# Gated delta-rule attention layer followed by a ternary-weight feed-forward block

A Trainium2 kernel in raw Bass, and a series of changes to it. Each change is traced through the code, then its result is given.

The kernel runs three phases, `setup`, `attention` and `feed_forward`, each a block with one instruction program per engine. In `attention` every engine runs a `step` function of its own, unrolled at both ends and held in a `Fori` loop of `BODY` = 8 steps between them; each stage works on tile `step + lag`, so 128 tiles of 32 tokens for 4 batches flow through a software pipeline. The scalar engine normalises the rows and evaluates exponentials, the pool forms statistics, keys and masks, the vector engine solves a triangular system per head, and the tensor engine does the products. Most buffers are rings of 2, 4 or 8 slots indexed by the tile number. Named semaphores, waited on with counts derived from the tile number, are what orders the engines.

## The inputs

The reference program's inputs, by name, type and shape:

~~~text
L0_attn_x: float32 [4, 4096, 512]
L0_attn_Wv: float32 [512, 512]
L0_attn_Wo: float32 [512, 512]
L0_attn_Wg: float32 [16, 512]
L0_attn_Wb: float32 [16, 512]
L0_ffn_weight: float32 [512, 512]
L0_ffn_ln_gamma: float32 [512]
L0_ffn_ln_beta: float32 [512]
~~~

## The kernel

This version passes the check below. Parts that the changes do not touch are left out, as marked.

~~~python
from contextlib import ExitStack
import concourse.bass as bass
from concourse import mybir
ALU = mybir.AluOpType
ACT = mybir.ActivationFunctionType
AX_X = mybir.AxisListType.X
F32 = mybir.dt.float32
F16 = mybir.dt.float16
I32 = mybir.dt.int32
RMAX = bass.bass_isa.ReduceOp.max
RADD = bass.bass_isa.ReduceOp.add
P = 128
B, T, D, H = 4, 4096, 512, 16
HD = D // H
C = P // B
KB = D // P
NT = T // C
BODY = 8
HALF = C // 2
LN_EPS = 1e-5
FFN_LN_EPS = 1e-3
QB, Q_EPS = 128.0, 1e-5
NORM2_MIN = 1e-24
LN_SHIFT = 40
G = 4
NG = NT // G
PARTS3 = ((0, 0), (0, 1), (1, 0))
def setup(nc, io, k):
    with ExitStack() as ctx:
        def sb(name, shape, dt=F32):
            return ctx.enter_context(nc.sbuf_tensor(name, shape, dt))
        def sem(name):
            return ctx.enter_context(nc.semaphore(name))
# ... lines 34 to 37 left out
        wt_g = sb("wt_g", [P, KB, 2 * H])
        top = sb("top", [P, 4])
        top_all = sb("top_all", [P, 4])
        top_floor = sb("top_floor", [P, 4])
        pow2 = sb("pow2", [P, 4])
        unit = sb("unit", [P, 4])
        down = sb("down", [P, 4])
        attn_down = sb("attn_down", [P, 1])
        thr = sb("thr", [P, 2])
        above = sb("above", [P, KB, D])
        below = sb("below", [P, KB, D])
        banks = [ctx.enter_context(nc.psum_tensor(f"sbank{i}", [P, D], F32)) for i in range(2)]
        names = ("v", "o", "g", "f")
        loaded = {n: sem(f"w_loaded_{n}") for n in names + ("rows", "bc")}
        ident_s, mask_s, pad_s = sem("ident_s"), sem("mask_s"), sem("pad_s")
        top_s, all_s, scale_s, thr_s = sem("top_s"), sem("all_s"), sem("scale_s"), sem("thr_s")
        turned, scaled, hi_s, lo_s = sem("turned"), sem("scaled"), sem("hi_s"), sem("lo_s")
        cmp_s, wq_s, rows_s = sem("cmp_s"), sem("wq_s"), sem("rows_s")
        turns = [(n, kb) for n in ("v", "o") for kb in range(KB)]
        block = ctx.enter_context(nc.Block())
        @block.sync
        def _(sp):
            for n, src in (("v", io["Wv"]), ("o", io["Wo"]), ("f", io["Wf"])):
                sp.dma_start(raw[n][:, :, :], src.rearrange("(k p) n -> p k n", p=P)).then_inc(loaded[n], 16)
            sp.dma_start(raw_g[0:H, :], io["Wb"]).then_inc(loaded["g"], 16)
            sp.dma_start(raw_g[H:2 * H, :], io["Wg"]).then_inc(loaded["g"], 16)
            sp.dma_start(gb_rows[0:KB, :], io["gamma"].rearrange("(k p) -> k p", p=P)).then_inc(loaded["rows"], 16)
            sp.dma_start(gb_rows[KB:2 * KB, :], io["beta"].rearrange("(k p) -> k p", p=P)).then_inc(loaded["rows"], 16)
            for dst, src in ((k["gamma_bc"], io["gamma"]), (k["beta_bc"], io["beta"])):
                sp.dma_start(dst[:, :], src.rearrange("(a n) -> a n", a=1).to_broadcast([P, D])).then_inc(loaded["bc"], 16)
            sp.wait_ge(loaded["bc"], 32)
        @block.gpsimd
        def _(pool):
            pool.memset(k["ident"][:, :], 0.0).then_inc(ident_s, 1)
            pool.memset(k["neg_mask"][:, :], -1.0).then_inc(mask_s, 1)
            pool.memset(k["neg_half"][:, :], -0.5)
            pool.memset(k["minus_one"][:, :], -1.0)
            pool.memset(k["mean_scales"][:, 0:1], -1.0 / D)
            pool.memset(k["mean_scales"][:, 1:2], -1.0 / D ** 1.5)
            pool.memset(k["ln_eps"][:, :], LN_EPS)
            pool.memset(k["z_gain"][:, :], 1.0 + FFN_LN_EPS)
            pool.memset(k["z_eps"][:, :], LN_EPS * FFN_LN_EPS)
            pool.memset(k["rn_bias"][:, :], LN_SHIFT / 2 * 0.6931471805599453)
            pool.wait_ge(ident_s, 1)
            pool.affine_select(out=k["ident"][:, :], in_=k["ident"][:, :], compare_op=ALU.not_equal, fill=1.0,
                               base=0, pattern=[[-1, P]], channel_multiplier=1).then_inc(ident_s, 1)
            pool.wait_ge(ident_s, 2)
            pool.wait_ge(mask_s, 1)
            for b in range(B):
                m = k["neg_mask"][C * b:C * b + C, :]
                pool.affine_select(out=m, in_=m, compare_op=ALU.is_gt, fill=0.0, base=0,
                                   pattern=[[1, C]], channel_multiplier=-1).then_inc(mask_s, 1)
# ... lines 90 to 114 left out
        def _(act):
            act.wait_ge(scale_s, 4)
            for n, (name, kb) in enumerate(turns):
                act.wait_ge(turned, n + 1)
                c = names.index(name)
                nc.scalar.activation(wt[name][:, kb, :], banks[n % 2][:, :], ACT.Identity,
                                     scale=down[:, c:c + 1]).then_inc(scaled, 1)
            act.wait_ge(turned, len(turns) + 1)
            nc.scalar.activation(wt_g[:, :, :].rearrange("p k n -> p (k n)"), banks[0][:, 0:KB * 2 * H], ACT.Identity,
                                 scale=down[:, 2:3]).then_inc(scaled, 1)
            act.wait_ge(turned, len(turns) + 2)
            nc.scalar.activation(k["gb_cols"][:, :], banks[1][:, 0:2 * KB], ACT.Copy).then_inc(rows_s, 1)
            act.wait_ge(rows_s, 1)
        @block.vector
        def _(dve):
# ... lines 130 to 135 left out
            dve.wait_ge(loaded["g"], 32)
            dve.tensor_reduce(top[0:2 * H, 2:3], raw_g[:, :], AX_X, ALU.max, apply_absolute_value=True).then_inc(top_s, 2)
            dve.wait_ge(loaded["f"], 16)
            dve.tensor_reduce(top[:, 3:4], raw["f"][:, :, :].rearrange("p k n -> p (k n)"), AX_X, ALU.add,
                              apply_absolute_value=True).then_inc(top_s, 1)
            dve.wait_ge(all_s, 2)
            dve.tensor_scalar(top_floor[:, :], top_all[:, :], 1e-30, None, ALU.max).then_inc(scale_s, 1)
            dve.wait_ge(scale_s, 1)
            dve.tensor_scalar(pow2[:, :].bitcast(I32), top_floor[:, :].bitcast(I32), 0x7F800000, None,
                              ALU.bitwise_and).then_inc(scale_s, 1)
            dve.wait_ge(scale_s, 2)
            dve.tensor_scalar(unit[:, :], pow2[:, :], 2.0, None, ALU.mult).then_inc(scale_s, 1)
            dve.wait_ge(scale_s, 3)
            dve.reciprocal(down[:, :], unit[:, :]).then_inc(scale_s, 1)
            dve.wait_ge(scale_s, 4)
            dve.tensor_tensor(attn_down[:, :], down[:, 0:1], down[:, 1:2], ALU.mult).then_inc(scale_s, 1)
# ... lines 152 to 154 left out
            dve.tensor_scalar(k["gate_unit"][:, :], unit[:, 2:3], -1.0, None, ALU.mult)
            dve.tensor_scalar(k["w_mean"][:, :], top_all[:, 3:4], 1.0 / (D * D), None, ALU.mult).then_inc(thr_s, 1)
            dve.wait_ge(thr_s, 1)
            dve.tensor_scalar(thr[:, 0:1], k["w_mean"][:, :], Q_EPS, 0.5, ALU.add, ALU.mult).then_inc(thr_s, 1)
            dve.tensor_scalar(thr[:, 1:2], k["w_mean"][:, :], Q_EPS, -0.5, ALU.add, ALU.mult).then_inc(thr_s, 1)
            dve.wait_ge(thr_s, 3)
            dve.tensor_scalar(above[:, :, :], raw["f"][:, :, :], thr[:, 0:1], None, ALU.is_gt).then_inc(cmp_s, 1)
            dve.tensor_scalar(below[:, :, :], raw["f"][:, :, :], thr[:, 1:2], None, ALU.is_lt).then_inc(cmp_s, 1)
            dve.wait_ge(cmp_s, 2)
            dve.tensor_tensor(k["wq"][:, :, :], above[:, :, :], below[:, :, :], ALU.subtract).then_inc(wq_s, 1)
# ... lines 165 to 169 left out
                dve.wait_ge(hi_s, n + 1)
                dve.tensor_tensor(parts[:, 1, :, :], full[:, :, :], parts[:, 0, :, :], ALU.subtract).then_inc(lo_s, 1)
            dve.wait_ge(lo_s, 3)
            dve.wait_ge(wq_s, 1)
LAG_LOAD = 12
LAG_STATS = 11
LAG_VAR = 10
LAG_XHAT = 9
LAG_TURN = 9
LAG_NORM = 8
LAG_V = 7
LAG_GRAM = 6
LAG_OUT = -1
LAG_Y = -2
LAG_RES = -3
LAG_STATS2 = -4
LAG_Z = -5
LAG_XN = -6
LAG_MAX = -7
FIRST, LAST = -LAG_LOAD, NT - 1 - LAG_MAX
def attention(nc, io, k):
    with ExitStack() as ctx:
        def sb(name, shape, dt=F32):
            return ctx.enter_context(nc.sbuf_tensor(name, shape, dt))
        def bank(name):
            return ctx.enter_context(nc.psum_tensor(name, [P, D], F32))
        def sem(name):
            return ctx.enter_context(nc.semaphore(name))
        x_in = sb("x_in", [P, 4, D])
        x_res = sb("x_res", [P, 4, D])
        ln_sum = sb("ln_sum", [P, 2])
        ln_mean = sb("ln_mean", [P, 4, 2])
        ln_var = sb("ln_var", [P, 2])
        ln_sc = sb("ln_sc", [P, 2, 4])
        unread = {(n, m): sb(f"unread_{n}_{m}", [P, D]) for n in ("ln", "y", "z") for m in ("sum", "var")}
        x_hat = sb("x_hat", [P, 4, D])
        x_sq = sb("x_sq", [P, 2, D])
        xt = sb("xt", [P, 4, 2, KB, P], F16)
        ss = sb("ss", [P, 2, H])
        ss_raw = sb("ss_raw", [P, H])
        ss_ln = sb("ss_ln", [P, H])
        rn0 = sb("rn0", [P, 2, H])
        rn_t = sb("rn_t", [P, 2, H])
        rn = sb("rn", [P, 2, H])
        val = sb("val", [P, 8, D])
        g_exp = sb("g_exp", [P, 2, 2 * H])
        g_den = sb("g_den", [P, 2 * H])
        gates = sb("gates", [P, 8, 2 * H])
        gate = sb("gate", [P, 8, H])
        key = sb("key", [P, 2, D])
        key_t = sb("key_t", [P, 8, H, C])
        key_b = sb("key_b", [P, 8, D])
        b_mask = sb("b_mask", [P, 2, H, C])
        m_t = sb("m_t", [P, 2, H, C])
        sys = sb("sys", [P, 2, C, C])
        t_t = sb("t_t", [P, 2, 2, H, C])
# ... lines 226 to 247 left out
        most = (HALF - 1) * HALF
        prod = ps_elim[:, 0:2 * most].rearrange("p (r n) -> p r n", r=2)
        x_loaded = [sem(f"x_loaded{i}") for i in range(4)]
        res_loaded = [sem(f"res_loaded{i}") for i in range(4)]
        x1_stored = [sem(f"x1_stored{i}") for i in range(4)]
        gate_done = [sem(f"gate_done{i}") for i in range(8)]
        elim_prod = [sem(f"elim_prod{i}") for i in range(2)]
        elim_done = [sem(f"elim_done{i}") for i in range(2)]
        names = """first_gate ln_sums ln_mean ln_var ln_veps ln_rstd ln_scale xhat_done sq_done xt_psum xt_hi xt_lo
            ss_sum ss_done ln_done rn0_done rn_sq rn_half rn_done v_psum g_psum v_done gexp_done gden_done gates_done gate_moved
            key_done keyt_done keyb_done bmask_done gram_psum mt_done
            sys_done diag_done tt_done
            pred_psum rhs_done err_psum err_done s_psum state_done
            pred_done o_done ot_psum ot_hi ot_lo y_psum
            y_sums y_mean y_var y_veps y_rstd y_scale shift_done x1_done
            z_sums z_mean z_var z_gain z_veps z_rstd z_scale z_done z_kept xng_done xn_done max_done""".split()
        s = {n: sem(n) for n in names}
        def spread(a):
            return a.unsqueeze(2).to_broadcast([P, H, HD])
        def heads(a):
            return a.rearrange("p (h e) -> p h e", h=H)
        def on(base, step, lag):
            n = times(base, BODY, step + lag)
            return n, (step + lag) % BODY, not isinstance(n, int) or 0 <= n < NT
        def upto(count):
            return min(count, NT) if isinstance(count, int) else count
        def times(base, many, more):
            return more if base is None else base * many + more
        def wait(eng, semaphore, count):
            if not isinstance(count, int) or count > 0:
                eng.wait_ge(semaphore, count)
        def quads(base, step, lag):
            return times(base, BODY // 4, (step + lag) // 4)
        def eights(base, step, lag):
            return times(base, BODY // 8, (step + lag) // 8)
        def run(eng, step):
            turns = (NT - LAG_LOAD) // BODY
            for j in range(FIRST, BODY):
                step(None, j)
            with eng.Fori(1, turns) as base:
                for i in range(BODY):
                    step(base, i)
            for j in range(turns * BODY, LAST + 1):
                step(None, j)
        def later(l, part):
            def at(ring):
                return xt[:, ring % 4, part, :, :].rearrange("p k (b t) -> p k b t", b=B)
            return (at(l + 3)[:, :, :, C - 1:C], at(l)[:, :, :, 0:C - 1],
                    ps_xt[:, :].rearrange("p (k b t) -> p k b t", k=KB, b=B))
        block = ctx.enter_context(nc.Block())
        def rows(t, base, step, lag):
            return t[:, bass.ds(times(base, BODY * C, (step + lag) * C), C), :]
        def tile(t, ring):
            return t[:, ring, :]
        @block.sync
        def _(sp):
            def step(base, j):
                n, l, live = on(base, j, LAG_LOAD)
                if live:
                    wait(sp, s["xhat_done"], n - 3)
                    wait(sp, s["sq_done"], n - 3)
                    wait(sp, s["ln_sums"], n - 3)
                    sp.dma_start(tile(x_in, l % 4), rows(io["x"], base, j, LAG_LOAD)).then_inc(x_loaded[l % 4], 16)
                n, l, live = on(base, j, LAG_GRAM)
                if live:
                    wait(sp, s["gates_done"], n + 1)
                    sp.dma_start(gate[1:P, l, :], gates[0:P - 1, l, H:2 * H]).then_inc(s["gate_moved"], 16)
                    wait(sp, s["gate_moved"], n * 16 + 16)
                    if isinstance(n, int) and n == 0:
                        sp.wait_ge(s["first_gate"], 1)
                    sp.dma_start(gate[0:P:C, l, :], gates[C - 1:P:C, (l - 1) % 8, H:2 * H]).then_inc(gate_done[l], 16)
                n, l, live = on(base, j, 0)
                if live:
# ... lines 321 to 331 left out
        def _(pool):
            pool.memset(state[:, 0, :], 0.0).then_inc(s["state_done"], 1)
            pool.memset(gates[:, BODY - 1, :], 0.0).then_inc(s["first_gate"], 1)
            def step(base, j):
                n, l, live = on(base, j, LAG_RES)
# ... lines 337 to 342 left out
                if live:
                    wait(pool, s["ln_var"], n + 1)
                    wait(pool, s["sq_done"], n - 1)
                    sc = ln_sc[:, l % 2, :]
                    pool.tensor_tensor(sc[:, 2:3], ln_var[:, l % 2:l % 2 + 1], k["ln_eps"][:, :], ALU.add).then_inc(s["ln_veps"], 1)
                    wait(pool, s["ln_veps"], n + 1)
                    pool.tensor_tensor(sc[:, 0:1], sc[:, 2:3], k["neg_half"][:, :], ALU.pow).then_inc(s["ln_rstd"], 1)
                    wait(pool, s["ln_rstd"], n + 1)
                    pool.tensor_tensor(sc[:, 1:2], ln_mean[:, l % 4, 0:1], sc[:, 0:1], ALU.mult).then_inc(s["ln_scale"], 1)
# ... lines 352 to 364 left out
                if live:
                    wait(pool, s["gates_done"], n + 1)
                    wait(pool, s["mt_done"], n - 1)
                    wait(pool, s["s_psum"], n - 7)
                    beta = gates[:, l, 0:H]
                    pool.tensor_tensor(b_mask[:, l % 2, :, :], spread(beta),
                                       k["neg_mask"][:, :].unsqueeze(1).to_broadcast([P, H, C]), ALU.mult).then_inc(s["bmask_done"], 1)
                    pool.tensor_tensor(heads(key_b[:, l, :]), heads(key[:, l % 2, :]), spread(beta),
                                       ALU.mult).then_inc(s["keyb_done"], 1)
                n, l, live = on(base, j, LAG_RES)
                if live:
                    wait(pool, s["y_var"], n + 1)
                    wait(pool, s["x1_done"], n - 1)
                    sc = y_sc[:, l % 2, :]
                    pool.tensor_tensor(sc[:, 2:3], y_var[:, l % 2:l % 2 + 1], k["attn_eps"][:, :], ALU.add).then_inc(s["y_veps"], 1)
                    wait(pool, s["y_veps"], n + 1)
                    pool.tensor_tensor(sc[:, 0:1], sc[:, 2:3], k["neg_half"][:, :], ALU.pow).then_inc(s["y_rstd"], 1)
                    wait(pool, s["y_rstd"], n + 1)
                    pool.tensor_tensor(sc[:, 1:2], y_mean[:, l % 4, 0:1], sc[:, 0:1], ALU.mult).then_inc(s["y_scale"], 1)
                n, l, live = on(base, j, LAG_V)
                if live:
                    wait(pool, s["rn_done"], n + 1)
                    wait(pool, s["keyt_done"], n - 1)
                    wait(pool, s["keyb_done"], n - 1)
                    pool.tensor_tensor(heads(key[:, l % 2, :]), heads(x_hat[:, l % 4, :]), spread(rn[:, l % 2, :]),
                                       ALU.mult).then_inc(s["key_done"], 1)
                n, l, live = on(base, j, LAG_Z)
                if live:
                    wait(pool, s["z_var"], n + 1)
                    wait(pool, s["z_done"], n - 1)
                    sc = z_sc[:, l % 2, :]
                    pool.tensor_tensor(sc[:, 2:3], z_var[:, l % 2:l % 2 + 1], k["z_gain"][:, :], ALU.mult).then_inc(s["z_gain"], 1)
                    wait(pool, s["z_gain"], n + 1)
                    pool.tensor_tensor(sc[:, 3:4], sc[:, 2:3], k["z_eps"][:, :], ALU.add).then_inc(s["z_veps"], 1)
                    wait(pool, s["z_veps"], n + 1)
                    pool.tensor_tensor(sc[:, 0:1], sc[:, 3:4], k["neg_half"][:, :], ALU.pow).then_inc(s["z_rstd"], 1)
                    wait(pool, s["z_rstd"], n + 1)
                    pool.tensor_tensor(sc[:, 1:2], z_mean[:, l % 4, 0:1], sc[:, 0:1], ALU.mult).then_inc(s["z_scale"], 1)
# ... lines 403 to 405 left out
                if live:
# ... lines 407 to 410 left out
                    wait(pool, s["max_done"], n - 1)
                    pool.tensor_tensor(xn[:, l % 2, :], xn_g[:, :], k["beta_bc"][:, :], ALU.add).then_inc(s["xn_done"], 1)
                n, l, live = on(base, j, 0)
                if live:
# ... lines 415 to 424 left out
        def _(act):
            def step(base, j):
# ... lines 427 to 469 left out
                if live:
                    wait(act, s["ln_scale"], n + 1)
                    act.wait_ge(x_loaded[l % 4], quads(base, j, LAG_XHAT) * 16 + 16)
                    wait(act, s["xt_psum"], n - 3)
                    wait(act, s["key_done"], n - 3)
                    sc = ln_sc[:, l % 2, :]
                    nc.scalar.activation(x_hat[:, l % 4, :], x_in[:, l % 4, :], ACT.Identity,
                                         scale=sc[:, 0:1], bias=sc[:, 1:2]).then_inc(s["xhat_done"], 1)
                    wait(act, s["ss_sum"], n - 1)
                    nc.scalar.activation(x_sq[:, l % 2, :], x_in[:, l % 4, :], ACT.Square,
                                         scale=sc[:, 0:1], bias=sc[:, 1:2]).then_inc(s["sq_done"], 1)
                n, l, live = on(base, j, LAG_NORM)
                if live:
                    wait(act, s["ss_done"], n + 1)
                    wait(act, s["rn0_done"], n)
                    nc.scalar.activation(ss_ln[:, :], ss[:, l % 2, :], ACT.Ln, scale=float(2 ** LN_SHIFT)).then_inc(s["ln_done"], 1)
                    wait(act, s["ln_done"], n + 1)
                    wait(act, s["rn_done"], n - 1)
                    nc.scalar.activation(rn0[:, l % 2, :], ss_ln[:, :], ACT.Exp, scale=-0.5,
                                         bias=k["rn_bias"][:, 0:1]).then_inc(s["rn0_done"], 1)
                n, l, live = on(base, j, LAG_RES)
                if live:
                    act.wait_ge(res_loaded[l % 4], quads(base, j, LAG_RES) * 16 + 16)
                    wait(act, s["x1_done"], n - 1)
                    wait(act, s["y_scale"], n + 1)
                    nc.scalar.activation(x_shift[:, l % 2, :], x_res[:, l % 4, :], ACT.Identity,
                                         bias=y_sc[:, l % 2, 1:2]).then_inc(s["shift_done"], 1)
                n, l, live = on(base, j, LAG_Z)
                if live:
# ... lines 499 to 502 left out
                    nc.scalar.activation(z[:, l % 2, :], x1[:, l % 4, :], ACT.Identity,
                                         scale=sc[:, 0:1], bias=sc[:, 1:2]).then_inc(s["z_done"], 1)
                n, l, live = on(base, j, LAG_V)
                if live:
                    wait(act, s["v_psum"], n + 1)
                    wait(act, s["o_done"], n - 7)
                    wait(act, s["rhs_done"], n - 7)
                    nc.scalar.activation(val[:, l, :], ps_v[:, :], ACT.Copy).then_inc(s["v_done"], 1)
                n, l, live = on(base, j, 0)
                if live:
# ... lines 513 to 523 left out
                if live:
                    wait(act, s["xt_psum"], n + 1)
                    wait(act, s["g_psum"], n - 3)
                    last, most, src = later(l, 0)
                    nc.scalar.activation(last, src[:, :, :, 0:1], ACT.Copy)
                    nc.scalar.activation(most, src[:, :, :, 1:C], ACT.Copy).then_inc(s["xt_hi"], 1)
                n, l, live = on(base, j, LAG_V)
                if live:
                    wait(act, s["g_psum"], n + 1)
                    wait(act, s["gden_done"], n - 1)
                    nc.scalar.activation(g_exp[:, l % 2, :], ps_g[:, 0:2 * H], ACT.Exp,
                                         scale=k["gate_unit"][:, 0:1]).then_inc(s["gexp_done"], 1)
                n, l, live = on(base, j, 0)
                if live:
                    wait(act, s["s_psum"], n + 1)
                    wait(act, s["pred_psum"], n)
                    nc.scalar.activation(state[:, (l + 1) % 2, :], ps_s[:, :], ACT.Copy).then_inc(s["state_done"], 1)
            nc.scalar.preload_act_table_set("natural_log_exp_and_others")
            run(act, step)
        @block.vector
        def _(dve):
            def pair(base, j, ahead):
                q = j // 2 + ahead
                return times(base, BODY // 2, q), base is not None or 0 <= q < NT // 2, q % 2, times(base, BODY // 4, q // 2)
            def systems(base, j):
                q, live, r, _ = pair(base, j, 2)
                if live and j % 2 == 0:
                    wait(dve, s["mt_done"], q * 2 + 2)
                    wait(dve, s["tt_done"], q - 1)
                    dve.transpose(sys[:, r, :, :], m_t[:, :, :, :].rearrange("p a h i -> p i (a h)")).then_inc(s["sys_done"], 1)
            def diagonal(base, j):
                q, live, r, _ = pair(base, j, 2)
                if live and j % 2 == 0:
                    dve.wait_ge(s["sys_done"], q + 1)
                    flat = sys[:, r, :, :].rearrange("p i k -> p (i k)")
                    dve.memset(flat[:, 0:C * C:C + 1], 1.0).then_inc(s["diag_done"], 1)
            def solve(base, j, part):
                lo, hi = (1, 8) if j % 2 == 0 else (8, HALF)
                mine = range(lo + (hi - lo) * part // 3, lo + (hi - lo) * (part + 1) // 3)
                for c in mine:
                    old, young = (pair(base, j, 1), c + HALF - 1), (pair(base, j, 2), c)
                    for (q, live, r, before), c in (old, young):
                        if not live:
                            continue
                        shape = [P, C - 1 - c, c]
                        tmp = prod[:, r, 0:(C - 1 - c) * c].rearrange("p (i k) -> p i k", k=c)
                        if c == 1:
                            dve.wait_ge(s["diag_done"], q + 1)
                        else:
                            dve.wait_ge(elim_done[r], before * (C - 2) + (c - 1))
                        dve.tensor_tensor(tmp, sys[:, r, c + 1:C, c:c + 1].to_broadcast(shape),
                                          sys[:, r, c:c + 1, 0:c].to_broadcast(shape), ALU.mult).then_inc(elim_prod[r], 1)
                    for (q, live, r, before), c in (old, young):
                        if not live:
                            continue
                        dst = sys[:, r, c + 1:C, 0:c]
                        tmp = prod[:, r, 0:(C - 1 - c) * c].rearrange("p (i k) -> p i k", k=c)
                        dve.wait_ge(elim_prod[r], before * (C - 2) + c)
                        dve.tensor_tensor(dst, dst, tmp, ALU.add).then_inc(elim_done[r], 1)
            def solved(base, j):
                q, live, r, before = pair(base, j, 1)
                if live and j % 2 == 1:
                    dve.wait_ge(elim_done[r], before * (C - 2) + (C - 2))
                    wait(dve, s["err_psum"], q * 2 - 2)
                    dve.transpose(t_t[:, r, :, :, :].rearrange("p a h i -> p i (a h)"), sys[:, r, :, :]).then_inc(s["tt_done"], 1)
            def step(base, j):
                n, l, live = on(base, j, 0)
                if live:
                    wait(dve, s["pred_psum"], n + 1)
                    wait(dve, s["v_done"], n + 1)
                    wait(dve, s["err_psum"], n - 1)
                    dve.tensor_tensor(rhs[:, l % 2, :], val[:, l, :], ps_chain[:, :], ALU.subtract).then_inc(s["rhs_done"], 1)
                systems(base, j)
                diagonal(base, j)
                solve(base, j, 0)
                n, l, live = on(base, j, LAG_NORM)
                y, t = rn0[:, l % 2, :], rn_t[:, :, :]
                if live:
                    wait(dve, s["rn0_done"], n + 1)
                    wait(dve, s["rn_half"], n)
                    dve.tensor_tensor(t[:, 0, :], y, y, ALU.mult).then_inc(s["rn_sq"], 1)
                m, k_l, k_live = on(base, j, LAG_TURN)
                if k_live:
                    wait(dve, s["sq_done"], m + 1)
                    wait(dve, s["ss_done"], m)
                    dve.tensor_reduce(ss_raw[:, :], heads(x_sq[:, k_l % 2, :]), AX_X, ALU.add).then_inc(s["ss_sum"], 1)
                if live:
                    wait(dve, s["rn_sq"], n + 1)
                    wait(dve, s["rn_done"], n)
                    dve.scalar_tensor_tensor(out=t[:, 1, :], in0=t[:, 0, :], scalar=-0.5, in1=ss[:, l % 2, :],
                                             op0=ALU.mult, op1=ALU.mult).then_inc(s["rn_half"], 1)
                if k_live:
                    wait(dve, s["ss_sum"], m + 1)
                    wait(dve, s["ln_done"], m - 1)
                    wait(dve, s["rn_half"], m - 1)
                    dve.tensor_scalar(ss[:, k_l % 2, :], ss_raw[:, :], NORM2_MIN, None, ALU.max).then_inc(s["ss_done"], 1)
                if live:
                    wait(dve, s["rn_half"], n + 1)
                    wait(dve, s["key_done"], n - 1)
                    dve.scalar_tensor_tensor(out=rn[:, l % 2, :], in0=t[:, 1, :], scalar=1.5, in1=y,
                                             op0=ALU.add, op1=ALU.mult).then_inc(s["rn_done"], 1)
                m, m_l, m_live = on(base, j, LAG_GRAM)
                if m_live:
                    wait(dve, s["gram_psum"], m + 1)
                    wait(dve, s["bmask_done"], m + 1)
                    wait(dve, s["sys_done"], times(base, BODY // 2, (j + LAG_GRAM) // 2))
                    flat = m_t[:, m_l % 2, :, :].rearrange("p h i -> p (h i)")
                    dve.tensor_tensor(flat, ps_gram[:, :], b_mask[:, m_l % 2, :, :].rearrange("p h i -> p (h i)"),
                                      ALU.mult).then_inc(s["mt_done"], 1)
                n, l, live = on(base, j, LAG_RES)
                if live:
                    wait(dve, s["z_done"], n - 3)
                    if not isinstance(n, int) or n >= 4:
                        dve.wait_ge(x1_stored[l % 4], quads(base, j, LAG_RES) * 16)
                    wait(dve, s["shift_done"], n + 1)
                    dve.scalar_tensor_tensor(out=x1[:, l % 4, :], in0=ps_y[:, :], scalar=y_sc[:, l % 2, 0:1], in1=x_shift[:, l % 2, :],
                                             op0=ALU.mult, op1=ALU.add).then_inc(s["x1_done"], 1)
                solve(base, j, 1)
                n, l, live = on(base, j, LAG_MAX)
# ... lines 643 to 653 left out
                if live:
                    wait(dve, s["xt_hi"], n + 1)
                    wait(dve, s["g_psum"], n - 3)
                    (last_hi, most_hi, src), (last, most, _) = later(l, 0), later(l, 1)
                    dve.tensor_tensor(last, src[:, :, :, 0:1], last_hi, ALU.subtract)
                    dve.tensor_tensor(most, src[:, :, :, 1:C], most_hi, ALU.subtract).then_inc(s["xt_lo"], 1)
                n, l, live = on(base, j, LAG_V)
                if live:
                    wait(dve, s["key_done"], n + 1)
                    wait(dve, s["pred_psum"], n - 7)
                    wait(dve, s["gram_psum"], n - 7)
                    dve.transpose(key_t[:, l, :, :], heads(key[:, l % 2, :])).then_inc(s["keyt_done"], 1)
                n, l, live = on(base, j, LAG_V)
                if live:
                    wait(dve, s["gexp_done"], n + 1)
                    wait(dve, s["gates_done"], n)
                    dve.tensor_scalar(g_den[:, :], g_exp[:, l % 2, :], 1.0, None, ALU.add).then_inc(s["gden_done"], 1)
                if live:
                    wait(dve, s["gden_done"], n + 1)
                    wait(dve, gate_done[(l + 1) % 8], eights(base, j, LAG_V + 1) * 16)
                    wait(dve, s["keyb_done"], n - 7)
                    wait(dve, s["o_done"], n - 7)
                    dve.reciprocal(gates[:, l, :], g_den[:, :]).then_inc(s["gates_done"], 1)
                solve(base, j, 2)
                solved(base, j)
            run(dve, step)
        @block.tensor
        def _(pe):
            def blocks():
                for h in range(H):
                    for b in range(B):
                        yield h, slice(C * b, C * b + C), slice(HD * h, HD * h + HD)
            def chain_ready(base, j):
                n, l, live = on(base, j, 0)
                if live:
                    wait(pe, s["state_done"], n + 1)
                    wait(pe, s["keyt_done"], n + 1)
            def error_ready(base, j):
                n, l, live = on(base, j, 0)
                if live:
                    wait(pe, s["tt_done"], times(base, BODY // 2, j // 2 + 1))
                    wait(pe, s["rhs_done"], n + 1)
            def gram_ready(base, j):
                n, l, live = on(base, j, LAG_GRAM)
                if live:
                    wait(pe, s["xt_lo"], upto(times(base, BODY, j + LAG_TURN)))
                    wait(pe, s["keyt_done"], n + 1)
            def update_ready(base, j):
                n, l, live = on(base, j, 0)
                if live:
                    wait(pe, s["keyb_done"], n + 1)
                    wait(pe, s["err_done"], n + 1)
            def project(out, lhs, weights, steps):
                for i in steps:
                    kb, (a, w) = i // 3, PARTS3[i % 3]
                    last = pe.matmul(out, lhs[:, a, kb, :], weights[:, w, kb, :], start=(i == 0), stop=(i == 3 * KB - 1))
                return last
            WHOLE = 3 * KB
            PART = WHOLE // 2
            def step(base, j):
# ... lines 714 to 721 left out
                if v_live:
                    wait(pe, s["v_done"], v)
                    wait(pe, s["xt_lo"], upto(v + 2))
                    project(ps_v[:, :], xt[:, v_l % 4], k["wv"], range(PART - 1))
# ... lines 726 to 736 left out
                if v_live:
                    project(ps_v[:, :], xt[:, v_l % 4], k["wv"], range(WHOLE - 1, WHOLE)).then_inc(s["v_psum"], 1)
                n, l, live = on(base, j, 0)
                if live:
# ... lines 741 to 781 left out
FLAG_LOAD = 5
FLAG_Z = 3
FLAG_T = 2
FLAG_CLIP = 1
FBODY = 8
def feed_forward(nc, io, k):
    with ExitStack() as ctx:
        def sb(name, shape, dt=F32):
            return ctx.enter_context(nc.sbuf_tensor(name, shape, dt))
        def sem(name):
            return ctx.enter_context(nc.semaphore(name))
# ... lines 793 to 814 left out
        ps_z = [ctx.enter_context(nc.psum_tensor(f"ps_z{i}", [P, G * P], F32)) for i in range(KB)]
        ps_f = [ctx.enter_context(nc.psum_tensor(f"ps_f{i}", [P, D], F32)) for i in range(G)]
# ... lines 817 to 821 left out
        def run(eng, step):
            for j in range(-FLAG_LOAD, FBODY):
                step(None, j)
            with eng.Fori(1, NG // FBODY - 1) as base:
                for i in range(FBODY):
                    step(base, i)
            for j in range(NG - FBODY, NG + 1):
                step(None, j)
        def on(base, step, lag):
            g = step + lag if base is None else base * FBODY + (step + lag)
            return g, (step + lag) % FBODY, not isinstance(g, int) or 0 <= g < NG
        def wait(eng, semaphore, count):
            if not isinstance(count, int) or count > 0:
                eng.wait_ge(semaphore, count)
# ... lines 836 to 879 left out
            def step(base, j):
                half(base, j, -1, 1)
                half(base, j, 0, 0)
# ... lines 883 to 886 left out
            def inputs(base, j, blocks):
                g, r, live = on(base, j, FLAG_T)
                for kb in blocks if live else ():
                    act.wait_ge(s["f_zt"], g * KB + (kb + 1))
                    if kb == 0:
                        wait(act, s["f_clip"], g)
                    nc.scalar.activation(u[:, kb, :], ps_z[kb][:, :], ACT.Identity, scale=gb[:, kb:kb + 1],
                                         bias=gb[:, KB + kb:KB + kb + 1]).then_inc(s["f_u"], 1)
            def outputs(base, j, lag, q):
                g, r, live = on(base, j, lag)
                for i in (2 * q, 2 * q + 1) if live else ():
                    if i == 2 * q:
                        act.wait_ge(s["f_ysc"], g * 2 + (q + 1))
                    wait(act, s["f_res"], (g - 1) * G + (i + 1))
                    nc.scalar.activation(yn[:, i, :], ps_f[i][:, :], ACT.Identity, scale=ysc[:, r % 2, i, 0:1],
                                         bias=ysc[:, r % 2, i, 1:2]).then_inc(s["f_yn"], 1)
            def step(base, j):
                outputs(base, j, -1, 1)
                g, r, live = on(base, j, FLAG_CLIP)
                if live:
                    act.wait_ge(s["f_clip"], g + 1)
                    wait(act, s["f_y"], (g - 1) * G)
                    nc.scalar.activation(xq[:, r % 2, 0, :, :], uc[:, :, :], ACT.Copy).then_inc(s["f_hi"], 1)
                inputs(base, j, (0, 1))
                outputs(base, j, 0, 0)
                inputs(base, j, (2, 3))
            run(act, step)
        @block.vector
        def _(dve):
# ... lines 916 to 929 left out
            def sums(base, j, lag, i):
                g, r, live = on(base, j, lag)
                if live:
                    dve.wait_ge(s["f_y"], g * G + (i + 1))
                    wait(dve, s["f_ysc"], g * 2 - 2)
                    wait(dve, s["f_stats"], (g - 1) * G + (i + 1))
                    dve.bn_stats(raw[:, i, :], ps_f[i][:, :]).then_inc(s["f_sums"], 1)
            def summed(base, j, lag, i):
                g, r, live = on(base, j, lag)
                if live:
                    dve.wait_ge(s["f_sums"], g * G + (i + 1))
            def stats(base, j, lag, i):
                g, r, live = on(base, j, lag)
                if live:
                    dve.bn_aggr(mv[:, r % 2, i, :], raw[:, i, :]).then_inc(s["f_stats"], 1)
            def norm(base, j, tiles):
                g, r, live = on(base, j, FLAG_Z)
                for i in tiles if live else ():
                    if i == 0:
                        dve.wait_ge(loaded[r], (g - r) * (16 // FBODY) + 16)
                        wait(dve, s["f_zt"], (g - 1) * KB)
                        dve.wait_ge(s["f_sc"], g + 1)
                    dve.tensor_scalar(z[:, r % 2, i, :], x1[:, r, i, :], sc[:, r % 2, i, 0:1], sc[:, r % 2, i, 1:2],
                                      ALU.mult, ALU.add).then_inc(s["f_z"], 1)
            def step(base, j):
                sums(base, j, -1, 3)
# ... lines 956 to 964 left out
                if live:
                    dve.wait_ge(s["f_u"], g * KB + KB)
                    wait(dve, s["f_lo"], g)
                    wait(dve, s["f_hi"], g)
                    dve.tensor_scalar(uc[:, :, :], u[:, :, :], QB - Q_EPS, -(QB - Q_EPS), ALU.min, ALU.max).then_inc(s["f_clip"], 1)
                sums(base, j, 0, 0)
                norm(base, j, (0, 1, 2))
# ... lines 972 to 984 left out
            def turn(base, j, kb):
                g, r, live = on(base, j, FLAG_T)
                if live:
                    if kb == 0:
                        pe.wait_ge(s["f_z"], g * G + G)
                    wait(pe, s["f_u"], (g - 1) * KB + (kb + 1))
                    for i in range(G):
                        last = pe.transpose(ps_z[kb][:, P * i:P * i + P], z[:, r % 2, i, P * kb:P * kb + P], k["ident"][:, :])
                    last.then_inc(s["f_zt"], 1)
# ... lines 994 to 1006 left out
            run(pe, step)
def build(nc, x, Wv, Wo, Wg, Wb, Wf, gamma, beta, out):
    io = dict(x=x, Wv=Wv, Wo=Wo, Wg=Wg, Wb=Wb, Wf=Wf, gamma=gamma, beta=beta, out=out)
    with ExitStack() as ctx:
        def sb(name, shape, dt=F32):
            return ctx.enter_context(nc.sbuf_tensor(name, shape, dt))
        k = dict(
            ident=sb("ident", [P, P]), neg_mask=sb("neg_mask", [P, C]), neg_half=sb("neg_half", [P, 1]),
            minus_one=sb("minus_one", [P, 1]), mean_scales=sb("mean_scales", [P, 2]), ln_eps=sb("ln_eps", [P, 1]), z_gain=sb("z_gain", [P, 1]), z_eps=sb("z_eps", [P, 1]),
            rn_bias=sb("rn_bias", [P, 1]),
            wv=sb("wv", [P, 2, KB, D], F16), wo=sb("wo", [P, 2, KB, D], F16),
            wgb=sb("wgb", [P, 2, KB, 2 * H], F16), wq=sb("wq", [P, KB, D], F16),
            w_mean=sb("w_mean", [P, 1]), attn_eps=sb("attn_eps", [P, 1]), gate_unit=sb("gate_unit", [P, 1]),
            gamma_bc=sb("gamma_bc", [P, D]), beta_bc=sb("beta_bc", [P, D]), gb_cols=sb("gb_cols", [P, 2 * KB]),
            z_scale=sb("z_scale", [P, 2 * NT]),
            row_max=sb("row_max", [P, NT]),
            x1_dram=nc.dram_tensor("x1_scratch", (NT, P, D), F32).ap(),
        )
        setup(nc, io, k)
        attention(nc, io, k)
        feed_forward(nc, io, k)
_INS = ["L0_attn_x", "L0_attn_Wv", "L0_attn_Wo", "L0_attn_Wg", "L0_attn_Wb", "L0_ffn_weight", "L0_ffn_ln_gamma", "L0_ffn_ln_beta"]
def kernel(**inputs):
# ... lines 1030 to 1035 left out
    for name in _INS:
        a = _np.ascontiguousarray(inputs[name])
        arrays[f"in_{name}"] = a
        args.append(nc.dram_tensor(f"in_{name}", a.shape, _mybir.dt.from_np(a.dtype), kind="ExternalInput").ap())
    out = nc.dram_tensor("out_0", (B, T, D), F32, kind="ExternalOutput").ap()
# ... lines 1041 to 1044 left out
~~~

## The check

Each version is built for the chip and then run in the instruction-level simulator with its race detector on. The run must end, and the outputs must be finite and agree with the reference within bounds. A version can fail by a data race (a PSUM bank conflict among them), a semaphore race, a deadlock, NaN or inf, wrong values, a read of memory that it has not written, or a refusal by the build. The simulator fills memory that was never written with NaN and refuses most reads of bytes that still belong to an earlier tile.

## Change 1, to the kernel above

~~~diff
--- before.py
+++ after.py
@@ -21,7 +21,6 @@
 FFN_LN_EPS = 1e-3
 QB, Q_EPS = 128.0, 1e-5
 NORM2_MIN = 1e-24
-LN_SHIFT = 40
 G = 4
 NG = NT // G
 PARTS3 = ((0, 0), (0, 1), (1, 0))
@@ -77,7 +76,6 @@
             pool.memset(k["ln_eps"][:, :], LN_EPS)
             pool.memset(k["z_gain"][:, :], 1.0 + FFN_LN_EPS)
             pool.memset(k["z_eps"][:, :], LN_EPS * FFN_LN_EPS)
-            pool.memset(k["rn_bias"][:, :], LN_SHIFT / 2 * 0.6931471805599453)
             pool.wait_ge(ident_s, 1)
             pool.affine_select(out=k["ident"][:, :], in_=k["ident"][:, :], compare_op=ALU.not_equal, fill=1.0,
                                base=0, pattern=[[-1, P]], channel_multiplier=1).then_inc(ident_s, 1)
@@ -176,7 +174,6 @@
 LAG_VAR = 10
 LAG_XHAT = 9
 LAG_TURN = 9
-LAG_NORM = 8
 LAG_V = 7
 LAG_GRAM = 6
 LAG_OUT = -1
@@ -207,9 +204,6 @@
         xt = sb("xt", [P, 4, 2, KB, P], F16)
         ss = sb("ss", [P, 2, H])
         ss_raw = sb("ss_raw", [P, H])
-        ss_ln = sb("ss_ln", [P, H])
-        rn0 = sb("rn0", [P, 2, H])
-        rn_t = sb("rn_t", [P, 2, H])
         rn = sb("rn", [P, 2, H])
         val = sb("val", [P, 8, D])
         g_exp = sb("g_exp", [P, 2, 2 * H])
@@ -383,6 +377,10 @@
                     pool.tensor_tensor(sc[:, 1:2], y_mean[:, l % 4, 0:1], sc[:, 0:1], ALU.mult).then_inc(s["y_scale"], 1)
                 n, l, live = on(base, j, LAG_V)
                 if live:
+                    wait(pool, s["ss_done"], n + 1)
+                    wait(pool, s["key_done"], n - 1)
+                    pool.tensor_tensor(rn[:, l % 2, :], ss[:, l % 2, :], k["neg_half"][:, 0:1].to_broadcast([P, H]),
+                                       ALU.pow).then_inc(s["rn_done"], 1)
                     wait(pool, s["rn_done"], n + 1)
                     wait(pool, s["keyt_done"], n - 1)
                     wait(pool, s["keyb_done"], n - 1)
@@ -478,15 +476,6 @@
                     wait(act, s["ss_sum"], n - 1)
                     nc.scalar.activation(x_sq[:, l % 2, :], x_in[:, l % 4, :], ACT.Square,
                                          scale=sc[:, 0:1], bias=sc[:, 1:2]).then_inc(s["sq_done"], 1)
-                n, l, live = on(base, j, LAG_NORM)
-                if live:
-                    wait(act, s["ss_done"], n + 1)
-                    wait(act, s["rn0_done"], n)
-                    nc.scalar.activation(ss_ln[:, :], ss[:, l % 2, :], ACT.Ln, scale=float(2 ** LN_SHIFT)).then_inc(s["ln_done"], 1)
-                    wait(act, s["ln_done"], n + 1)
-                    wait(act, s["rn_done"], n - 1)
-                    nc.scalar.activation(rn0[:, l % 2, :], ss_ln[:, :], ACT.Exp, scale=-0.5,
-                                         bias=k["rn_bias"][:, 0:1]).then_inc(s["rn0_done"], 1)
                 n, l, live = on(base, j, LAG_RES)
                 if live:
                     act.wait_ge(res_loaded[l % 4], quads(base, j, LAG_RES) * 16 + 16)
@@ -596,32 +585,11 @@
                 systems(base, j)
                 diagonal(base, j)
                 solve(base, j, 0)
-                n, l, live = on(base, j, LAG_NORM)
-                y, t = rn0[:, l % 2, :], rn_t[:, :, :]
-                if live:
-                    wait(dve, s["rn0_done"], n + 1)
-                    wait(dve, s["rn_half"], n)
-                    dve.tensor_tensor(t[:, 0, :], y, y, ALU.mult).then_inc(s["rn_sq"], 1)
-                m, k_l, k_live = on(base, j, LAG_TURN)
-                if k_live:
-                    wait(dve, s["sq_done"], m + 1)
-                    wait(dve, s["ss_done"], m)
-                    dve.tensor_reduce(ss_raw[:, :], heads(x_sq[:, k_l % 2, :]), AX_X, ALU.add).then_inc(s["ss_sum"], 1)
-                if live:
-                    wait(dve, s["rn_sq"], n + 1)
-                    wait(dve, s["rn_done"], n)
-                    dve.scalar_tensor_tensor(out=t[:, 1, :], in0=t[:, 0, :], scalar=-0.5, in1=ss[:, l % 2, :],
-                                             op0=ALU.mult, op1=ALU.mult).then_inc(s["rn_half"], 1)
-                if k_live:
-                    wait(dve, s["ss_sum"], m + 1)
-                    wait(dve, s["ln_done"], m - 1)
-                    wait(dve, s["rn_half"], m - 1)
-                    dve.tensor_scalar(ss[:, k_l % 2, :], ss_raw[:, :], NORM2_MIN, None, ALU.max).then_inc(s["ss_done"], 1)
-                if live:
-                    wait(dve, s["rn_half"], n + 1)
-                    wait(dve, s["key_done"], n - 1)
-                    dve.scalar_tensor_tensor(out=rn[:, l % 2, :], in0=t[:, 1, :], scalar=1.5, in1=y,
-                                             op0=ALU.add, op1=ALU.mult).then_inc(s["rn_done"], 1)
+                n, l, live = on(base, j, LAG_TURN)
+                if live:
+                    wait(dve, s["sq_done"], n + 1)
+                    wait(dve, s["ss_done"], n)
+                    dve.tensor_reduce(ss_raw[:, :], heads(x_sq[:, l % 2, :]), AX_X, ALU.add).then_inc(s["ss_sum"], 1)
                 m, m_l, m_live = on(base, j, LAG_GRAM)
                 if m_live:
                     wait(dve, s["gram_psum"], m + 1)
@@ -630,6 +598,11 @@
                     flat = m_t[:, m_l % 2, :, :].rearrange("p h i -> p (h i)")
                     dve.tensor_tensor(flat, ps_gram[:, :], b_mask[:, m_l % 2, :, :].rearrange("p h i -> p (h i)"),
                                       ALU.mult).then_inc(s["mt_done"], 1)
+                n, l, live = on(base, j, LAG_TURN)
+                if live:
+                    wait(dve, s["ss_sum"], n + 1)
+                    wait(dve, s["rn_done"], n - 1)
+                    dve.tensor_scalar(ss[:, l % 2, :], ss_raw[:, :], NORM2_MIN, None, ALU.max).then_inc(s["ss_done"], 1)
                 n, l, live = on(base, j, LAG_RES)
                 if live:
                     wait(dve, s["z_done"], n - 3)
@@ -1013,7 +986,6 @@
         k = dict(
             ident=sb("ident", [P, P]), neg_mask=sb("neg_mask", [P, C]), neg_half=sb("neg_half", [P, 1]),
             minus_one=sb("minus_one", [P, 1]), mean_scales=sb("mean_scales", [P, 2]), ln_eps=sb("ln_eps", [P, 1]), z_gain=sb("z_gain", [P, 1]), z_eps=sb("z_eps", [P, 1]),
-            rn_bias=sb("rn_bias", [P, 1]),
             wv=sb("wv", [P, 2, KB, D], F16), wo=sb("wo", [P, 2, KB, D], F16),
             wgb=sb("wgb", [P, 2, KB, 2 * H], F16), wq=sb("wq", [P, KB, D], F16),
             w_mean=sb("w_mean", [P, 1]), attn_eps=sb("attn_eps", [P, 1]), gate_unit=sb("gate_unit", [P, 1]),
~~~

The change drops the Ln/Exp and Newton steps that produced `rn` and has the pool raise `ss` to the power -0.5 just before it forms `key`. Two things are to be checked: whether the pool can reach `rn_done` of n - 1 without work the vector engine issues after that wait, and whether each slot of `ss` and `rn` is overwritten only after its last reader.

In vector step j the `LAG_TURN` blocks handle tile n = j + 9, so `wait(dve, s["rn_done"], n - 1)` asks for j + 8, the power step of tile j + 7, which the pool issues in its step j. That instruction waits for `ss_done` of j + 8, from vector step j - 2, and for `key_done` of j + 6, its own count. Ahead of it, `LAG_GRAM` waits for `gates_done` of j + 7 and `mt_done` of j + 5, and `LAG_RES` for `x1_done` of j - 4; vector steps j - 1, j - 2 and j - 2 supply these. Each lies before the wait, and the other waits there, such as `s_psum` of j - 1, need nothing past vector step j - 1, so no circle forms.

`ss` has two slots: tile n overwrites tile n - 2, whose reader, the power step, raises `rn_done` to exactly n - 1. `rn` has two slots as well; tile n waits for `key_done` of n - 1, raised by the multiply that read tile n - 2. The single `ss_raw` is rewritten only after `ss_done` of n, when tile n - 1 has been floored. Raising the floored sum to -0.5 is the inverse norm that `key` needs.

Verdict: it passes the check.

Result: the version passed the check.

## Change 2, on top of change 1

~~~diff
--- before.py
+++ after.py
@@ -248,7 +248,7 @@
         elim_prod = [sem(f"elim_prod{i}") for i in range(2)]
         elim_done = [sem(f"elim_done{i}") for i in range(2)]
         names = """first_gate ln_sums ln_mean ln_var ln_veps ln_rstd ln_scale xhat_done sq_done xt_psum xt_hi xt_lo
-            ss_sum ss_done ln_done rn0_done rn_sq rn_half rn_done v_psum g_psum v_done gexp_done gden_done gates_done gate_moved
+            ss_sum ss_done rn_done v_psum g_psum v_done gexp_done gden_done gates_done gate_moved
             key_done keyt_done keyb_done bmask_done gram_psum mt_done
             sys_done diag_done tt_done
             pred_psum rhs_done err_psum err_done s_psum state_done
@@ -519,7 +519,7 @@
                 n, l, live = on(base, j, LAG_V)
                 if live:
                     wait(act, s["g_psum"], n + 1)
-                    wait(act, s["gden_done"], n - 1)
+                    wait(act, s["gates_done"], n - 1)
                     nc.scalar.activation(g_exp[:, l % 2, :], ps_g[:, 0:2 * H], ACT.Exp,
                                          scale=k["gate_unit"][:, 0:1]).then_inc(s["gexp_done"], 1)
                 n, l, live = on(base, j, 0)
~~~

The change removes four semaphore names from the attention phase and makes the scalar engine wait on `gates_done` instead of `gden_done` before it writes `g_exp`. Two things are to be checked: whether `gates_done` at n - 1 is reached without anything that waits for this `g_exp` write, and whether no remaining code looks up `ln_done`, `rn0_done`, `rn_sq` or `rn_half`.

In scalar step j the `g_exp` write is for tile n = j + 7, and it now waits for `gates_done` of j + 6, the reciprocal of tile j + 5 in vector step j - 2. That reciprocal waits for `gden_done` of j + 6, whose producer needs `gexp_done` of j + 6, the scalar write of step j - 2. Its other waits ask for the gate copy of tile j - 2 and for `keyb_done` and `o_done` of j - 2. The new write raises `gexp_done` to j + 8, which none of these need. The slot is safe too: the reciprocal of tile n - 2 starts only after `gden_done` of n - 1, when the `tensor_scalar` has read tile n - 2 from the same `g_exp` slot.

The four names were the counts of the `ACT.Ln` and `ACT.Exp` pair for `rn0` and of the Newton steps. The version it starts from has deleted those instructions with their waits, and its `ss` and `rn` steps use `ss_sum`, `ss_done`, `rn_done` and `key_done`. All four of those stay in `names`, as do `gden_done` and `gates_done`.

Verdict: it passes the check.

Result: the version passed the check.

## Change 3, on top of change 2

~~~diff
--- before.py
+++ after.py
@@ -588,7 +588,7 @@
                 n, l, live = on(base, j, LAG_TURN)
                 if live:
                     wait(dve, s["sq_done"], n + 1)
-                    wait(dve, s["ss_done"], n)
+                    wait(dve, s["rn_done"], n)
                     dve.tensor_reduce(ss_raw[:, :], heads(x_sq[:, l % 2, :]), AX_X, ALU.add).then_inc(s["ss_sum"], 1)
                 m, m_l, m_live = on(base, j, LAG_GRAM)
                 if m_live:
~~~

The change makes the vector engine's `tensor_reduce` into `ss_raw` wait for `rn_done` at n where it waited for `ss_done` at n. Two things are to be checked: whether the pool can bring `rn_done` to n without any increment the vector engine issues after this wait, and whether that count implies the previous tile's `tensor_scalar` has finished reading `ss_raw`.

In vector step -7 the `LAG_TURN` reduce has n = 2 and waits for `rn_done` of 2. That count comes from the power step of tile 1, under `LAG_V` in pool step -6. Earlier in the same pool step `LAG_GRAM` is live with n = 0, and `wait(pool, s["gates_done"], n + 1)` asks for 1. The first increment of `gates_done` belongs to `dve.reciprocal(gates[:, l, :], g_den[:, :])` for tile 0, under `LAG_V` in vector step -7, which is printed after the reduce.

The Trainium skill's PSUM page states that the vector queue is strict FIFO, so that reciprocal cannot pass the parked reduce. `rn_done` stands at 1, since pool step -7 had no live `LAG_GRAM` tile in front of tile 0's power step, and `gates_done` stands at 0. Reduce waits for pool, pool waits for reciprocal, reciprocal waits behind reduce: the circle is closed.

The `ss_raw` order itself is implied. The power step of tile n - 1 waits for `ss_done` of n, raised once the `tensor_scalar` has read `ss_raw`. The count is a valid guard, but it cannot arrive.

Verdict: it deadlocks.

Result: the version deadlocked.

~~~text
DeadlockException: Deadlock detected!
simulate(): machine quiescent with 24 timeline(s) still parked — deadlock:
  core 0 I-247: parked on SemWait { wait: SyncWait { sync_type: semaphore, id: 164, ant_name: Some("gates_done"), wait_mode: sem_ge_imm, wait_value: Some(1), wait_reg: None }, receive_overhead_ns: 0 }
  core 0 I-2848: parked on SemWait { wait: SyncWait { sync_type: semaphore, id: 159, ant_name: Some("v_psum"), wait_mode: sem_ge_imm, wait_value: Some(2), wait_reg: None }, receive_overhead_ns: 8 }
  core 0 I-2850: parked on DeviceAcquire { device: Engine { engine: Activation, component: WAIT_STAGE }, role: OTHER, parts: DeviceParts { mask: 65535, mode: 0 } }
  core 0 I-2851: parked on DeviceAcquire { device: Engine { engine: Activation, component: WAIT_STAGE }, role: OTHER, parts: DeviceParts { mask: 65535, mode: 0 } }
[cut]
~~~

## Change 4, on top of change 2

~~~diff
--- before.py
+++ after.py
@@ -174,6 +174,7 @@
 LAG_VAR = 10
 LAG_XHAT = 9
 LAG_TURN = 9
+LAG_NORM = 8
 LAG_V = 7
 LAG_GRAM = 6
 LAG_OUT = -1
@@ -519,7 +520,7 @@
                 n, l, live = on(base, j, LAG_V)
                 if live:
                     wait(act, s["g_psum"], n + 1)
-                    wait(act, s["gates_done"], n - 1)
+                    wait(act, s["gden_done"], n - 1)
                     nc.scalar.activation(g_exp[:, l % 2, :], ps_g[:, 0:2 * H], ACT.Exp,
                                          scale=k["gate_unit"][:, 0:1]).then_inc(s["gexp_done"], 1)
                 n, l, live = on(base, j, 0)
~~~

The change defines the constant `LAG_NORM` and makes the scalar engine wait on `gden_done` instead of `gates_done` before it writes `g_exp`. Two things are to be checked: whether `gden_done` at n - 1 proves that the last reader of the `g_exp` slot being overwritten has finished, and whether `gden_done` is still created in `names` and incremented once per tile.

`g_exp` has two slots, so the scalar write of tile n lands where tile n - 2 stood. The vector instruction that reads that slot is `dve.tensor_scalar(g_den[:, :], g_exp[:, l % 2, :], 1.0, None, ALU.add)`, and `gden_done` is attached to it. The Trainium skill's PSUM page says that an increment attached to an engine instruction fires when it completes, so n - 1 means tiles 0 to n - 2 have been read. The reciprocal behind `gates_done` reads `g_den`, not `g_exp`. With n = j + 7, the needed addition lies in vector step j - 2 and waits for `gexp_done` of n - 1 and `gates_done` of n - 2, neither of which needs the new write.

`names` in the version it starts from still holds `gexp_done gden_done gates_done`. The addition sits under `LAG_V` and adds 1 for each live tile; steps -7 to 120 make tiles 0 to 127 live once each, giving 128 increments. The waits for n = 0 and 1 have counts of 0 or less and are skipped. `LAG_NORM = 8` only binds a number: `FIRST` and `LAST` come from `LAG_LOAD` and `LAG_MAX`.

Verdict: it passes the check.

Result: the version passed the check.
